# A change to a kernel

A Trainium2 kernel in raw Bass. Each change is traced through the code before it is run; then its result is given, and at the end why.

## The inputs

From the reference program:

~~~python
kernel_name = 'mk_flamingo_gated_d1_seqx_r8_808dc8'
~~~

The reference program's inputs, by name, type and shape:

~~~text
x: float32 [2, 512, 128]
ctx_1024: float32 [2, 32, 128]
g_xattn: float32 [1]
g_ffn: float32 [1]
L0_xattn_Wq: float32 [128, 128]
L0_xattn_bq: float32 [128]
L0_xattn_Wk: float32 [128, 128]
L0_xattn_bk: float32 [128]
L0_xattn_Wv: float32 [128, 128]
L0_xattn_bv: float32 [128]
L0_xattn_Wo: float32 [128, 128]
L0_ffn_Wg: float32 [8, 128]
L0_ffn_W1: float32 [8, 128, 512]
L0_ffn_b1: float32 [8, 512]
L0_ffn_W2: float32 [8, 512, 128]
L0_ffn_b2: float32 [8, 128]
~~~

## The kernel

This version passes the check below. Parts that the changes do not touch are left out, as marked.

~~~python
from contextlib import ExitStack
import concourse.bass as bass
from concourse import mybir
ALU = mybir.AluOpType
ACT = mybir.ActivationFunctionType
AX = mybir.AxisListType
F32 = mybir.dt.float32
F16 = mybir.dt.float16
I32 = mybir.dt.int32
U32 = mybir.dt.uint32
BF16 = mybir.dt.bfloat16
LN_EPS = 1e-5
# ... lines 13 to 16 left out
W_SCALE = 256.0
H_SCALE = 16.0
B2_SCALE = 256.0
def gated_block(nc, x, ctx_in, g_xattn, g_ffn, Wq, bq, Wk, bk, Wv, bv, Wo, Wg, W1, b1, W2, b2, out):
    B, N, D = x.shape
    M = ctx_in.shape[1]
    H = 16
    HD = D // H
    E, _, I = W1.shape
    P = 128
    T = N // P
    G = H * M // P
    HG = H // G
    C = I // P
    VC = HG * HD + HG
# ... lines 32 to 47 stand in the diff
        def sem(name):
            return stack.enter_context(nc.semaphore(name))
        bank = [stack.enter_context(nc.psum_tensor(f"bank{i}", [P, 512], F32)) for i in range(8)]
        ones = sb("ones", [P, P], F32)
# ... lines 52 to 56 left out
        neg_sel = sb("neg_sel", [MAX_ROWS, G, HG, M], BF16)
        expert_no = sb("expert_no", [P, E], F32)
        ident_h = sb("ident_h", [P, P], F16)
# ... lines 60 to 69 stand in the diff
        wvo_sb = sb("wvo_sb", [P, 2, D], F32)
# ... lines 71 to 77 left out
        wvT, woT, smallT = turned[:, 0:D], turned[:, D:2 * D], turned[:, C_SMALL:C_SMALL + R_ALL]
# ... lines 79 to 84 left out
        half_gate = sb("half_gate", [P, 2], F32)
# ... lines 86 to 108 left out
        p_hi = sb("p_hi", [P, B, G, N], F16)
        p_lo = sb("p_lo", [P, B, G, N], F16)
        r_den = sb("r_den", [P, B, T, G, HG], F32)
        o32 = xln
        o_hi = sb("o_hi", [P, B, N], F16)
        o_lo = sb("o_lo", [P, B, N], F16)
# ... lines 115 to 171 stand in the diff
            sem(n) for n in ("ident_done", "head_mask_done", "sel33_done", "ones33_done", "warm_done",
# ... lines 173 to 189 left out
        pv_ps, o_done, oT_ps, o_hi_done, o_lo_done, attn_ps = (
            sem(n) for n in ("pv_ps", "o_done", "oT_ps", "o_hi_done", "o_lo_done", "attn_ps"))
        zln_done, zT_ps, zT_done, rows_done = (sem(n) for n in ("zln_done", "zT_ps", "zT_done", "rows_done"))
# ... lines 193 to 205 stand in the diff
        tok = x.rearrange("b (p t) d -> p b t d", t=T)
# ... lines 207 to 222 left out
        route_bank = bank[6]
# ... lines 224 to 234 stand in the diff
        @block.sync
        def _(sp):
            sp.dma_start(wk_sb[:, :], Wk).then_inc(ld_wk, 16)
# ... lines 238 to 249 left out
            for e in range(E):
                sp.dma_start(raw1[:, e, :], W1[e]).then_inc(ld_w[e], 16)
                sp.dma_start(raw2[:, e, :].rearrange("p (c d) -> p c d", c=C),
                             W2[e].rearrange("(c p) d -> p c d", p=P)).then_inc(ld_w[e], 16)
# ... lines 254 to 294 stand in the diff
                tiles = slice(half * T // 2, (half + 1) * T // 2)
                sp.wait_ge(out_done, half + 2)
                sp.dma_start(out_tok[:, 1, tiles], out_sb[:, 1, tiles]).then_inc(stored, 16)
            sp.wait_ge(stored, 16 * 3)
        @block.gpsimd
        def _(pool):
# ... lines 301 to 327 left out
            gp.affine_select(out=neg_sel[:, :, :, :], in_=neg_sel[:, :, :, :], pattern=[[-HG, G], [-1, HG], [0, M]],
                             compare_op=ALU.not_equal, fill=-1.0, base=0, channel_multiplier=1).then_inc(pool_step, 1)
            gp.affine_select(out=group_mask[:, :, :], in_=group_mask[:, :, :], pattern=[[0, G], [-M, HG]],
                             compare_op=ALU.is_ge, fill=0.0, base=0, channel_multiplier=1).then_inc(pool_step, 1)
            rstd_of(0)
# ... lines 333 to 339 stand in the diff
                             channel_multiplier=1).then_inc(neg_sel_done, 1)
            gp.affine_select(out=group_mask[:, :, :], in_=group_mask[:, :, :], pattern=[[0, G], [M, HG]],
# ... lines 342 to 347 stand in the diff
                    raw, hi, lo = ((raw1, W1_HI, W1_LO), (raw2, W2_HI, W2_LO))[n]
                    pool.wait_ge(w_hi_act, 2 * e + n + 1)
                    gp.tensor_scalar(raw[:, e, :], raw[:, e, :], W_SCALE, 0.0, ALU.mult, ALU.add).then_inc(w_step, 1)
# ... lines 351 to 357 stand in the diff
            v_ = v32[:, :, :].rearrange("p b (h d) -> p b h d", h=H)
            gp.tensor_tensor(v_, v_, group_mask[:, :, :].rearrange("p g h -> p (g h)").unsqueeze(1).unsqueeze(3)
                             .to_broadcast(heads), ALU.mult).then_inc(v_step, 1)
# ... lines 361 to 363 left out
            gp.tensor_tensor(v_hi, v_, unit[:, :].rearrange("p (u c) -> p u c", c=HG * HD),
                             ALU.mult).then_inc(v_step, 1)
# ... lines 366 to 425 stand in the diff
            act.dma_start(ctx_sb[:, :], ctx_in.rearrange("b m d -> (b m) d")).then_inc(ld_ctx, 16)
            def halves_high(dst, b, ready, done):
                for half, cols in enumerate(HALVES):
# ... lines 429 to 432 left out
            def weights_high(e, *which):
                act.wait_ge(ld_w[e], 32)
                for n in which or range(2):
                    raw, hi = ((raw1, W1_HI), (raw2, W2_HI))[n]
                    ac.activation(wall_e[:, e, hi:hi + I], raw[:, e, :], ACT.Copy, scale=W_SCALE).then_inc(w_hi_act, 1)
# ... lines 438 to 455 left out
            def o_high(b):
                halves_high(o_hi, b, oT_ps, o_hi_done)
            def z_whole(b):
                for half, cols in enumerate(HALVES):
                    act.wait_ge(zT_ps, 2 * b + half + 1)
                    ac.copy(zT[:, b, cols], half_bank[half][:, 0:N // 2]).then_inc(zT_done, 1)
# ... lines 462 to 470 stand in the diff
                        turn_bank[m % 2][:, 0:k * P].bitcast(F16)).then_inc(turn_done, 1)
            def gelus(n):
# ... lines 473 to 485 stand in the diff
            ac.copy(wkT[:, :], wkT_bank).then_inc(wkT_done, 1)
            act.wait_ge(ctxT_ps, 1)
            ac.copy(ctxT[:, :], ctxT_bank).then_inc(ctxT_done, 1)
# ... lines 489 to 519 left out
            p_high(0, 3)
# ... lines 521 to 527 stand in the diff
            act.wait_ge(bias_col_done, 2)
            for g in range(G):
# ... lines 530 to 559 stand in the diff
            def product(out_, a_hi, a_lo, b_hi, b_lo, start=True, stop=True):
                te.matmul(out_, a_hi, b_hi, start=start, stop=False, skip_group_check=True)
                te.matmul(out_, a_hi, b_lo, start=False, stop=False, skip_group_check=True)
# ... lines 563 to 653 left out
            def attention_out(b):
                for half in range(2):
                    pe.wait_ge(o_hi_done, 2 * b + half + 1)
                    pe.wait_ge(o_lo_done, 2 * b + half + 1)
                    for u in range(2):
                        rows = slice((2 * half + u) * P, (2 * half + u + 1) * P)
# ... lines 660 to 662 left out
            def router(b):
# ... lines 664 to 681 stand in the diff
                                       pick[:, b, t, k, :].unsqueeze(1).to_broadcast([P, T - t, E]), start=False,
# ... lines 683 to 717 stand in the diff
                    t_ = product(up_bank[n % 3][:, cols], w[:, W1_HI + c * P:W1_HI + (c + 1) * P],
# ... lines 719 to 731 stand in the diff
                pe.wait_ge(lo_done, n + 1)
                for c in range(C):
# ... lines 734 to 807 left out
                less_maxima(1, g)
# ... lines 809 to 833 stand in the diff
            count = [0]
            def link(ins):
                count[0] += 1
                ins.then_inc(dve_step, 1)
                dve.wait_ge(dve_step, count[0])
# ... lines 839 to 883 left out
            def b2_low():
                dve.wait_ge(b2_hi_done, 1)
                at = wall_e[32:33, :, B2_AT:B2_AT + D]
                ve.scalar_tensor_tensor(out=at, in0=b2_sb[32:33, :, :], scalar=B2_SCALE, in1=at, op0=ALU.mult,
                                        op1=ALU.subtract).then_inc(b2_done, 1)
            def gate_constants():
                dve.wait_ge(tanh_done, 1)
                ve.tensor_scalar(half_gate[:, 0:1], tanh_g[:, 1:2], 0.5 / (H_SCALE * W_SCALE), None, ALU.mult)
                link(ve.tensor_scalar(half_gate[:, 1:2], tanh_g[:, 1:2], -0.5 / (H_SCALE * W_SCALE), None, ALU.mult))
            def p_low(b, g):
                if (b, g) in P_HI_DVE:
                    dve.wait_ge(exp_done, b * G + g + 1)
                    ve.tensor_copy(p_hi[:, b, g, :], p32[:, b, g, :]).then_inc(p_hi_dve, 1)
                    dve.wait_ge(p_hi_dve, P_HI_DVE.index((b, g)) + 1)
                else:
                    dve.wait_ge(p_hi_done, b * G + g + 1 - sum(at < (b, g) for at in P_HI_DVE))
                ve.tensor_tensor(p_lo[:, b, g, :], p32[:, b, g, :], p_hi[:, b, g, :],
                                 ALU.subtract).then_inc(p_lo_done, 1)
# ... lines 902 to 916 left out
            def residual(b):
                for half in range(2):
                    tiles = slice(2 * half, 2 * half + 2)
                    dve.wait_ge(attn_ps, 2 * b + half + 1)
                    link(ve.scalar_tensor_tensor(
                        out=x1[:, b, tiles].rearrange("p t d -> p (t d)"), in0=half_bank[half][:, 0:N // 2],
                        scalar=1.0 / (O_SCALE * WO_SCALE), in1=x_sb[:, b, tiles].rearrange("p t d -> p (t d)"),
                        op0=ALU.mult, op1=ALU.add))
                    i_ = stats_of(x1, b, 2 * half, 2 * half + 1)
# ... lines 926 to 942 stand in the diff
                wide = [P, T, K2, E]
                ve.tensor_tensor(pick[:, b, 0:T, :, :],
                                 expert_no[:, :].unsqueeze(1).unsqueeze(1).to_broadcast(wide),
                                 top8_at[:, b, :, 0:K2].unsqueeze(3).to_broadcast(wide),
                                 ALU.is_equal).then_inc(pick_done, 1)
                ve.tensor_tensor(gap[:, b, :], top8[:, b, :, 0], top8[:, b, :, 1], ALU.subtract).then_inc(gap_done, 1)
            def locate(b):
                dve.wait_ge(pick_done, b + 1)
# ... lines 951 to 982 stand in the diff
                    dve.wait_ge(down_ps, n - 2)
# ... lines 984 to 986 left out
                ve.scalar_tensor_tensor(out=h_lo[:, k, :, :], in0=h32[k][:, :, :], scalar=H_SCALE,
                                        in1=h_hi[:, k, :, :], op0=ALU.mult, op1=ALU.subtract).then_inc(lo_done, 1)
# ... lines 989 to 1013 stand in the diff
# ... lines 1014 to 1048 left out
            maxima(1, 3)
# ... lines 1050 to 1085 stand in the diff
    import numpy as np
# ... lines 1087 to 1093 left out
        args.append(nc.dram_tensor(name, a.shape, mybir.dt.from_np(a.dtype), kind="ExternalInput").ap())
# ... lines 1095 to 1098 left out
~~~

## The check

Each version is built for the chip and then run in the instruction-level simulator with its race detector on. The run must end, and the outputs must be finite and agree with the reference within bounds. A version can fail by a data race, a semaphore race, a deadlock, NaN or inf, wrong values, a read of memory that it has not written, or a refusal by the build. The simulator fills memory that was never written with NaN and refuses most reads of bytes that still belong to an earlier tile.

## Change 1, to the kernel above

~~~diff
--- before.py
+++ after.py
@@ -32,16 +32,22 @@
     BIAS_ROWS = 33
     MAX_ROWS = 32 + H
     K2 = 2
-    SPARE = (N * K2 - E) // P
+    SPARE = (B * N * K2 - E) // P
     NB = E + SPARE
-    NBLK = B * NB
+    RING = 7
+    CAP = B * N
+    CHUNKS = CAP // P
+    RW = D + 2
+    ID_AT, GATE_AT = D, D + 1
+    ON_DVE = (4, 5, 6, 7)
+    ON_POOL = (0, 1, 2, 3)
     W1_HI, W1_LO, W2_HI, W2_LO, B2_AT, B1_AT = 0, I, 2 * I, 3 * I, 4 * I, 4 * I + D
     WR = B1_AT + 2 * C
     B2_ROWS = 33
     assert (B, N, D, M, E, I) == (2, 512, 128, 32, 8, 512)
     R_WG, R_B1, R_ALL = 0, E, E + E * C
     C_SMALL = 2 * D
-    assert NB * P >= N * K2 and SPARE == 7
+    assert NB * P >= B * N * K2 and SPARE == 15 and CHUNKS == 8
     with ExitStack() as stack:
         def sb(name, shape, dt):
             return stack.enter_context(nc.sbuf_tensor(name, shape, dt))
@@ -60,10 +66,10 @@
         before = sb("before", [P, P], F16)
         ones_h = sb("ones_h", [P, P], F16)
         b2_rows = sb("b2_rows", [P, P], F16)
-        fills = sb("fills", [P, E, 4], F32)
-        spare_of = sb("spare_of", [P, E, E, 4], F32)
-        spare_end = sb("spare_end", [1, SPARE, E - 1], F32)
-        zeros = sb("zeros", [P, 2 * D], F16)
+        fills = sb("fills", [1, E, CHUNKS - 1], F32)
+        below = sb("below", [1, E, E], F32)
+        spare_no = sb("spare_no", [1, SPARE, E - 1], F32)
+        spare_next = sb("spare_next", [1, SPARE], F32)
         x_sb = sb("x_sb", [P, B, T, D], F32)
         ctx_sb = sb("ctx_sb", [B * M, D], F32)
         wk_sb = sb("wk_sb", [P, D], F32)
@@ -115,57 +121,58 @@
         x1 = sb("x1", [P, B, T, D], F32)
         zln = xln
         zT = k_bd[:, :, :, :].rearrange("p b h m -> p b (h m)")
-        rows = sb("rows", [P, B, T, 2 * D], F16)
+        rows = sb("rows", [P, B, T, K2, RW], U32)
+        rows_h, rows_f, rows_i = (rows[:, :, :, :, :].bitcast(dt) for dt in (F16, F32, I32))
         logits = sb("logits", [P, B, T, E], F32)
         top8 = sb("top8", [P, B, T, E], F32)
         top8_at = sb("top8_at", [P, B, T, E], U32)
         pick = sb("pick", [P, B, T + 1, K2, E], F16)
         gap = sb("gap", [P, B, T], F32)
         th = sb("th", [P, B, T], F32)
-        w_1 = sb("w_1", [P, B, T], F32)
-        w_2 = sb("w_2", [P, B, T], F32)
-        fuller = sb("fuller", [P, E, 4], F32)
-        spare_cnt = sb("spare_cnt", [P, E, E, 4], F32)
-        spare_at = sb("spare_at", [P, B, E], F32)
-        moved = sb("moved", [P, T, E], F32)
-        place = sb("place", [P, T, E], F32)
         picked = sb("picked", [P, T, K2, E], F32)
         inside = sb("inside", [P, T, K2], F32)
         slot = sb("slot", [P, B, T, K2], U32)
-        ends = sb("ends", [1, SPARE, E - 1], F32)
-        spare_n = sb("spare_n", [1, SPARE], F32)
-        spare_e = sb("spare_e", [1, B, SPARE], I32)
+        fuller = sb("fuller", [1, E, CHUNKS - 1], F32)
+        spares = sb("spares", [1, E], F32)
+        spares_below = sb("spares_below", [1, E, E], F32)
+        spare_first = sb("spare_first", [1, E], F32)
+        reached = sb("reached", [1, SPARE, E - 1], F32)
+        spare_expert = sb("spare_expert", [1, SPARE], F32)
+        spare_base = sb("spare_base", [1, SPARE], F32)
+        spare_chunk = sb("spare_chunk", [1, SPARE], F32)
+        spare_v = sb("spare_v", [1, SPARE], I32)
         raw1 = sb("raw1", [P, E, I], F32)
         raw2 = sb("raw2", [P, E, C * D], F32)
         wall = sb("wall", [P, E * WR // 2], U32)
-        spare_raw = sb("spare_raw", [P, SPARE * WR // 2], U32)
+        spare_raw = sb("spare_raw", [P, RING * WR // 2], U32)
         wall_e = wall[:, :].bitcast(F16).rearrange("p (e w) -> p e w", e=E)
-        spare_w = spare_raw[:, :].bitcast(F16).rearrange("p (j w) -> p j w", j=SPARE)
+        spare_w = spare_raw[:, :].bitcast(F16).rearrange("p (j w) -> p j w", j=RING)
         unit = sb("unit", [P, B * D], F32)
-        z_rows = sb("z_rows", [P, B, NB, 2 * D], F16)
-        zTb = raw1[:, :, :].rearrange("p e i -> p (e i)").bitcast(F16)[:, 0:NBLK * 2 * P].rearrange(
-            "p (n h t) -> p n h t", n=NBLK, h=2)
+        z_rows = sb("z_rows", [P, NB, RW], U32)
+        z_h, z_f, z_i = (z_rows[:, :, :].bitcast(dt) for dt in (F16, F32, I32))
+        zTb = raw1[:, :, :].rearrange("p e i -> p (e i)").bitcast(F16)[:, 0:NB * 2 * P].rearrange(
+            "p (n h t) -> p n h t", n=NB, h=2)
         h32 = [p32[:, 0, i, :].rearrange("p (c t) -> p c t", c=C) for i in range(3)]
         h_hl = p32[:, 1, 0:3, :].rearrange("p g n -> p (g n)").bitcast(F16).rearrange(
             "p (h i c t) -> p h i c t", h=2, i=3, c=C)
         h_hi, h_lo = h_hl[:, 0], h_hl[:, 1]
-        taken = [p_hi[:, b].rearrange("p g n -> p (g n)").bitcast(F32).rearrange("p (t k d) -> p t k d", t=T, k=K2)
+        taken = [p_hi[:, b].rearrange("p g n -> p (g n)").bitcast(F32).rearrange("p (k t d) -> p k t d", t=T, k=K2)
                  for b in range(B)]
-        o_blk = raw2[:, :, :].rearrange("p e i -> p (e i)")[:, 0:NBLK * D].rearrange("p (n d) -> p n d", n=NBLK)
-        half_y = p_lo[:, 0, 0:2].rearrange("p g n -> p (g n)").bitcast(F32).rearrange("p (t d) -> p t d", t=T)
+        o_blk = raw2[:, :, :].rearrange("p e i -> p (e i)")[:, 0:NB * D].rearrange("p (n d) -> p n d", n=NB)
+        half_y = [p_lo[:, b, 0:2].rearrange("p g n -> p (g n)").bitcast(F32) for b in range(B)]
         out_sb = xln
         warm = p_hi[:, 1, 0, :]
-        sent = [nc.dram_tensor(f"sent{b}", [NB * P, 2 * D], F16).ap() for b in range(B)]
-        made = [nc.dram_tensor(f"made{b}", [NB * P, D], F32).ap() for b in range(B)]
+        sent = nc.dram_tensor("sent", [E * CAP, RW], U32).ap()
+        made = nc.dram_tensor("made", [K2 * CAP + 4 * P, D], F32).ap()
         ld_x = [sem(f"ld_x{b}") for b in range(B)]
         ld_ctx, ld_wk, ld_wvo, ld_small, ld_wq, ld_bk, ld_bq, ld_bv, ld_g, ld_b2 = (
             sem(n) for n in ("ld_ctx", "ld_wk", "ld_wvo", "ld_small", "ld_wq", "ld_bk", "ld_bq", "ld_bv", "ld_g",
                              "ld_b2"))
         ld_w = [sem(f"ld_w{e}") for e in range(E)]
         stored = sem("stored")
-        pool_step, w_step, max_consts, neg_sel_done, group_mask_done, route_consts, zeros_done, b2_cleared = (
+        pool_step, w_step, max_consts, neg_sel_done, group_mask_done, route_consts, b2_cleared = (
             sem(n) for n in ("pool_step", "w_step", "max_consts", "neg_sel_done", "group_mask_done", "route_consts",
-                             "zeros_done", "b2_cleared"))
+                             "b2_cleared"))
         wkT_ps, ctxT_ps, bq33_ps, turned_ps, kT_ps, v_ps, g_ps = (
             sem(n) for n in ("wkT_ps", "ctxT_ps", "bq33_ps", "turned_ps", "kT_ps", "v_ps", "g_ps"))
         ident_done, head_mask_done, sel33_done, ones33_done, warm_done, cleared_early = (
@@ -193,13 +200,14 @@
         logits_ps, pick_done, gap_done, th_done, rank_ps, slot_done, spare_done = (
             sem(n) for n in ("logits_ps", "pick_done", "gap_done", "th_done", "rank_ps", "slot_done", "spare_done"))
         b2_hi_done, b2_done, b1_done = sem("b2_hi_done"), sem("b2_done"), sem("b1_done")
-        cleared = [sem(f"cleared{b}") for b in range(B)]
+        cleared, zeros_done, no_token, rows_twice, weighed = (
+            sem(n) for n in ("cleared", "zeros_done", "no_token", "rows_twice", "weighed"))
         scattered = [sem(f"scattered{b}") for b in range(B)]
-        z_loaded = [[sem(f"z_loaded{b}_{i}") for i in range(3)] for b in range(B)]
-        spare_loaded = [sem(f"spare_loaded{j}") for j in range(SPARE)]
-        kept = [sem(f"kept{b}") for b in range(B)]
-        gathered = [[sem(f"gathered{b}_{t}") for t in range(T)] for b in range(B)]
-        w_hi_act, w_split = sem("w_hi_act"), sem("w_split")
+        z_got = [sem(f"z_got{m}") for m in range((NB + 1) // 2)]
+        spare_loaded = [sem(f"spare_loaded{j}") for j in range(RING)]
+        put = sem("put")
+        back = [[sem(f"back{b}_{k}") for k in range(K2)] for b in range(B)]
+        w_hi_act, w_split, w_split_dve = sem("w_hi_act"), sem("w_split"), sem("w_split_dve")
         turn_ps, turn_done, up_ps, gelu_done, hi_done, lo_done, down_ps, o_kept = (
             sem(n) for n in ("turn_ps", "turn_done", "up_ps", "gelu_done", "hi_done", "lo_done", "down_ps", "o_kept"))
         out_done = sem("out_done")
@@ -224,11 +232,7 @@
         up_bank = [bank[2], bank[3], bank[7]]
         turn_bank = [bank[4], bank[0]]
         down_bank = [bank[5], bank[1]]
-        Z_LOADS = [(0, 4), (4, 8), (8, NB)]
-        STORES = [(0, 4), (4, 8), (8, 12), (12, NB)]
-        TURNS = []
-        for b in range(B):
-            TURNS += [tuple(range(b * NB + j, b * NB + min(j + 2, NB))) for j in range(0, NB, 2)]
+        TURNS = [tuple(range(j, min(j + 2, NB))) for j in range(0, NB, 2)]
         P_HI_DVE = [(0, 0), (0, 2)]
         HALVES = [slice(0, N // 2), slice(N // 2, N)]
         block = stack.enter_context(nc.Block())
@@ -254,41 +258,38 @@
             sp.wait_ge(b2_cleared, 1)
             for r in (0, 32):
                 sp.dma_start(b2_sb[r:r + 1, :, :], b2.rearrange("(a e) d -> a e d", a=1)).then_inc(ld_b2, 16)
-            sp.wait_ge(zeros_done, 1)
-            for b in range(B):
-                sp.dma_start(sent[b].rearrange("(j p) c -> p j c", p=P),
-                             zeros[:, :].unsqueeze(1).to_broadcast([P, NB, 2 * D])).then_inc(cleared[b], 16)
-            def load_rows(b):
-                sp.wait_ge(scattered[b], 16 * T * K2)
-                for i, (j0, j1) in enumerate(Z_LOADS):
-                    sp.dma_start(z_rows[:, b, j0:j1, :],
-                                 sent[b][j0 * P:j1 * P, :].rearrange("(j p) c -> p j c", p=P)).then_inc(
-                                     z_loaded[b][i], 16)
-            def load_spare(b):
-                sp.wait_ge(spare_done, b + 1)
-                if b == 0:
-                    sp.wait_ge(w_split, 2 * E)
+            sp.wait_ge(no_token, 1)
+            sp.dma_start(sent.rearrange("(p j r) c -> p j (r c)", p=P, r=4),
+                         z_rows[:, 0:4, :].rearrange("p r c -> p (r c)").unsqueeze(1).to_broadcast(
+                             [P, E * CAP // (4 * P), 4 * RW])).then_inc(cleared, 16)
+            def spare(j):
+                sp.wait_ge(spare_done, 1)
+                return sp.value_load(spare_v[0:1, j:j + 1], min_val=0, max_val=E * CHUNKS - 1)
+            def load_spare(j, v):
+                if j == 0:
                     sp.wait_ge(b2_done, 1)
                     sp.wait_ge(b1_done, 1)
-                for j in range(SPARE):
-                    e = sp.value_load(spare_e[0:1, b, j:j + 1], min_val=0, max_val=E - 1)
-                    if b:
-                        sp.wait_ge(down_ps, (b - 1) * NB + E + j + 1)
-                    sp.dma_start(spare_raw[:, j * WR // 2:(j + 1) * WR // 2],
-                                 wall[:, bass.ds(e * (WR // 2), WR // 2)]).then_inc(spare_loaded[j], 16)
-            def keep(b, *which):
-                for i in which:
-                    j0, j1 = STORES[i]
-                    sp.wait_ge(o_kept, b * NB + j1)
-                    sp.dma_start(made[b][j0 * P:j1 * P, :].rearrange("(j p) d -> p j d", p=P),
-                                 o_blk[:, b * NB + j0:b * NB + j1, :]).then_inc(kept[b], 16)
-            load_rows(0)
-            load_spare(0)
-            keep(0, 0, 1)
-            load_rows(1)
-            keep(0, 2, 3)
-            load_spare(1)
-            keep(1, 0, 1, 2, 3)
+                    sp.wait_ge(w_split, 2 * len(ON_POOL))
+                    sp.wait_ge(w_split_dve, 2 * len(ON_DVE))
+                if j >= RING:
+                    sp.wait_ge(down_ps, E + j - RING + 1)
+                sp.dma_start(spare_raw[:, (j % RING) * WR // 2:(j % RING + 1) * WR // 2],
+                             wall[:, bass.ds((v // CHUNKS) * (WR // 2), WR // 2)]).then_inc(spare_loaded[j % RING], 16)
+            def spare_rows(j, v):
+                sp.dma_start(z_rows[:, E + j, :], sent[bass.ds(v * P, P), :]).then_inc(z_got[(E + j) // 2], 16)
+            for b in range(B):
+                sp.wait_ge(scattered[b], 16 * T * K2)
+            for m in range(E // 2):
+                sp.dma_start(z_rows[:, 2 * m:2 * m + 2, :],
+                             sent.rearrange("(e r) c -> r e c", e=E)[0:P, 2 * m:2 * m + 2, :]).then_inc(z_got[m], 16)
+            for j in range(SPARE):
+                v = spare(j)
+                spare_rows(j, v)
+                load_spare(j, v)
+            sp.wait_ge(put, 16 * NB)
+            for k in range(K2):
+                sp.dma_start(taken[0][:, k], made[k * CAP:k * CAP + N, :].rearrange("(p t) d -> p t d", t=T)
+                             ).then_inc(back[0][k], 16)
             sp.wait_ge(out_done, 1)
             sp.dma_start(out_tok[:, 0], out_sb[:, 0]).then_inc(stored, 16)
             for half in range(2):
@@ -333,7 +334,6 @@
             pool.wait_ge(xln_done, 2)
             gp.memset(unit[:, :], 1.0).then_inc(pool_step, 1)
             gp.memset(b2_sb[:, :, :], 0.0).then_inc(b2_cleared, 1)
-            gp.memset(zeros[:, :], 0.0).then_inc(zeros_done, 1)
             pool.wait_ge(pool_step, 8)
             gp.affine_select(out=neg_sel[:, :, :, :], in_=neg_sel[:, :, :, :], pattern=[[-HG, G], [-1, HG], [0, M]],
                              compare_op=ALU.not_equal, fill=-1.0, base=-32,
@@ -342,6 +342,36 @@
                              compare_op=ALU.is_ge, fill=0.0, base=M - 1,
                              channel_multiplier=-1).then_inc(group_mask_done, 1)
             rstd_of(1)
+            gp.iota(rows_i[:, :, :, :, ID_AT], [[N, B], [1, T], [CAP, K2]], base=0, channel_multiplier=T,
+                    allow_small_or_imprecise_dtypes=True).then_inc(route_consts, 1)
+            pool.wait_ge(zeros_done, 1)
+            gp.iota(z_i[:, 0:4, ID_AT], [[1, 4]], base=K2 * CAP, channel_multiplier=4,
+                    allow_small_or_imprecise_dtypes=True).then_inc(no_token, 1)
+            gp.iota(spare_no[:, :, :], [[1, SPARE], [0, E - 1]], base=0, channel_multiplier=0,
+                    allow_small_or_imprecise_dtypes=True).then_inc(route_consts, 1)
+            gp.iota(spare_next[:, :], [[1, SPARE]], base=1, channel_multiplier=0,
+                    allow_small_or_imprecise_dtypes=True).then_inc(route_consts, 1)
+            pool.wait_ge(pool_step, 9)
+            gp.affine_select(out=ident_h[:, :], in_=ones[:, :], pattern=[[-1, P]], compare_op=ALU.is_equal, fill=0.0,
+                             base=0, channel_multiplier=1).then_inc(route_consts, 1)
+            gp.affine_select(out=before[:, :], in_=ones[:, :], pattern=[[1, P]], compare_op=ALU.is_gt, fill=0.0,
+                             base=0, channel_multiplier=-1).then_inc(route_consts, 1)
+            gp.memset(ones_h[:, :], 1.0).then_inc(route_consts, 1)
+            gp.memset(pick[:, :, :, :, :], 0.0).then_inc(route_consts, 1)
+            gp.iota(expert_no[:, :], [[1, E]], base=0, channel_multiplier=0,
+                    allow_small_or_imprecise_dtypes=True).then_inc(route_consts, 1)
+            gp.iota(fills[:, :, :], [[0, E], [P, CHUNKS - 1]], base=P, channel_multiplier=0,
+                    allow_small_or_imprecise_dtypes=True).then_inc(route_consts, 1)
+            gp.memset(below[:, :, :], 1.0).then_inc(pool_step, 1)
+            gp.memset(b2_rows[:, :], 0.0).then_inc(pool_step, 1)
+            gp.memset(wall_e[:, :, B2_AT:B2_AT + D], 0.0).then_inc(route_consts, 1)
+            pool.wait_ge(pool_step, 11)
+            pool.wait_ge(route_consts, 10)
+            for r in (0, 32):
+                gp.memset(b2_rows[r:r + 1, :], H_SCALE * W_SCALE / B2_SCALE).then_inc(route_consts, 1)
+            pool.wait_ge(route_consts, 12)
+            gp.affine_select(out=below[:, :, :], in_=below[:, :, :], pattern=[[1, E], [-1, E]],
+                             compare_op=ALU.is_gt, fill=0.0, base=0, channel_multiplier=0).then_inc(route_consts, 1)
             def split_weights(e, *which):
                 pool.wait_ge(ld_w[e], 32)
                 for n in which or range(2):
@@ -351,7 +381,6 @@
                     pool.wait_ge(w_step, 2 * e + n + 1)
                     gp.tensor_tensor(wall_e[:, e, lo:lo + I], raw[:, e, :], wall_e[:, e, hi:hi + I],
                                      ALU.subtract).then_inc(w_split, 1)
-            split_weights(0, 0)
             heads = [P, B, H, HD]
             pool.wait_ge(group_mask_done, 1)
             pool.wait_ge(v32_done, 1)
@@ -366,60 +395,31 @@
             pool.wait_ge(v_step, 2)
             gp.tensor_tensor(v_lo[:, :, :, :].rearrange("p b g c -> p (b g) c"), v_, v_hi,
                              ALU.subtract).then_inc(v_done, 1)
-            pool.wait_ge(pool_step, 9)
-            gp.affine_select(out=ident_h[:, :], in_=ones[:, :], pattern=[[-1, P]], compare_op=ALU.is_equal, fill=0.0,
-                             base=0, channel_multiplier=1).then_inc(route_consts, 1)
-            gp.affine_select(out=before[:, :], in_=ones[:, :], pattern=[[1, P]], compare_op=ALU.is_gt, fill=0.0,
-                             base=0, channel_multiplier=-1).then_inc(route_consts, 1)
-            gp.memset(ones_h[:, :], 1.0).then_inc(route_consts, 1)
-            gp.memset(pick[:, :, :, :, :], 0.0).then_inc(route_consts, 1)
-            gp.iota(expert_no[:, :], [[1, E]], base=0, channel_multiplier=0,
-                    allow_small_or_imprecise_dtypes=True).then_inc(route_consts, 1)
-            gp.iota(spare_end[:, :, :], [[P, SPARE], [-P, E - 1]], base=P * (E - 2), channel_multiplier=0,
-                    allow_small_or_imprecise_dtypes=True).then_inc(route_consts, 1)
-            for k in range(4):
-                gp.memset(fills[:, :, k], P * (k + 1.0) if k < 3 else -1.0).then_inc(route_consts, 1)
-            gp.memset(spare_of[:, :, :, :], float(P)).then_inc(pool_step, 1)
-            gp.memset(b2_rows[:, :], 0.0).then_inc(pool_step, 1)
-            gp.memset(wall_e[:, :, B2_AT:B2_AT + D], 0.0).then_inc(route_consts, 1)
-            pool.wait_ge(pool_step, 11)
-            pool.wait_ge(route_consts, 11)
-            for r in (0, 32):
-                gp.memset(b2_rows[r:r + 1, :], H_SCALE * W_SCALE / B2_SCALE).then_inc(route_consts, 1)
-            pool.wait_ge(route_consts, 13)
-            gp.affine_select(out=spare_of[:, :, :, :], in_=spare_of[:, :, :, :], pattern=[[1, E], [-1, E], [0, 4]],
-                             compare_op=ALU.is_gt, fill=0.0, base=0, channel_multiplier=0).then_inc(pool_step, 1)
-            pool.wait_ge(pool_step, 12)
-            gp.iota(spare_of[:, :, :, 3], [[-P // E, E], [0, E]], base=P * (E - 1) // E, channel_multiplier=0,
-                    allow_small_or_imprecise_dtypes=True).then_inc(route_consts, 1)
-            split_weights(0, 1)
+            split_weights(0)
             split_weights(1)
             pool.wait_ge(p_lo_done, G)
             split_weights(2)
+            split_weights(3)
             rstd_of(2)
-            for e in range(3, E):
-                split_weights(e)
-            def scatter(b):
-                pool.wait_ge(cleared[b], 16)
+            def scatter(b, *tiles):
+                pool.wait_ge(cleared, 16)
                 pool.wait_ge(rows_done, b + 1)
+                pool.wait_ge(rows_twice, b + 1)
                 pool.wait_ge(slot_done, b + 1)
-                for t in range(T):
+                pool.wait_ge(weighed, b + 1)
+                for t in tiles:
                     for k in range(K2):
                         gp.indirect_dma_start(
-                            sent[b], bass.IndirectOffsetOnAxis(ap=slot[:, b, t, k:k + 1], axis=0),
-                            rows[:, b, t, :], None).then_inc(scattered[b], 16)
-            def gather(b):
-                pool.wait_ge(kept[b], 16 * len(STORES))
-                for t in range(T):
-                    for k in range(K2):
-                        gp.indirect_dma_start(
-                            taken[b][:, t, k, :], None, made[b],
-                            bass.IndirectOffsetOnAxis(ap=slot[:, b, t, k:k + 1], axis=0)).then_inc(gathered[b][t], 16)
-            scatter(0)
+                            sent, bass.IndirectOffsetOnAxis(ap=slot[:, b, t, k:k + 1], axis=0),
+                            rows[:, b, t, k, :], None).then_inc(scattered[b], 16)
+            scatter(0, 0)
             rstd_of(3)
-            scatter(1)
-            gather(0)
-            gather(1)
+            scatter(0, 1, 2, 3)
+            scatter(1, 0, 1, 2, 3)
+            for n in range(NB):
+                pool.wait_ge(o_kept, n + 1)
+                gp.indirect_dma_start(made, bass.IndirectOffsetOnAxis(ap=z_rows[:, n, ID_AT:ID_AT + 1], axis=0),
+                                      o_blk[:, n, :], None).then_inc(put, 16)
         @block.scalar
         def _(act):
             ac = nc.scalar
@@ -462,9 +462,13 @@
             def router_tanh(b):
                 act.wait_ge(gap_done, b + 1)
                 ac.activation(th[:, b, :], gap[:, b, :], ACT.Tanh, scale=0.5).then_inc(th_done, 1)
+            def rows_again(b):
+                act.wait_ge(rows_done, b + 1)
+                ac.copy(rows_h[:, b, :, 1, 0:2 * D], rows_h[:, b, :, 0, 0:2 * D]).then_inc(rows_twice, 1)
             def keep_turned(m):
                 if m == 0:
-                    act.wait_ge(w_split, 2 * E)
+                    act.wait_ge(w_split, 2 * len(ON_POOL))
+                    act.wait_ge(w_split_dve, 2 * len(ON_DVE))
                 act.wait_ge(turn_ps, m + 1)
                 n, k = TURNS[m][0], len(TURNS[m])
                 ac.copy(zTb[:, n:n + k, :, :].rearrange("p n h t -> p (n h t)"),
@@ -473,13 +477,13 @@
                 act.wait_ge(up_ps, n + 1)
                 if n >= 3:
                     act.wait_ge(lo_done, n - 2)
-                b, j = divmod(n, NB)
                 for c in range(C):
-                    if j < E:
-                        bias = smallT[:, R_B1 + j * C + c:R_B1 + j * C + c + 1]
+                    if n < E:
+                        bias = smallT[:, R_B1 + n * C + c:R_B1 + n * C + c + 1]
                     else:
-                        bias = spare_w[:, j - E, B1_AT + 2 * c:B1_AT + 2 * c + 2].bitcast(F32)
-                        act.wait_ge(spare_loaded[j - E], 16 * (b + 1))
+                        turn_no, at = divmod(n - E, RING)
+                        bias = spare_w[:, at, B1_AT + 2 * c:B1_AT + 2 * c + 2].bitcast(F32)
+                        act.wait_ge(spare_loaded[at], 16 * (turn_no + 1))
                     ac.activation(h32[n % 3][:, c, :], up_bank[n % 3][:, c * P:(c + 1) * P], ACT.Gelu, bias=bias,
                                   scale=1.0 / W_SCALE).then_inc(gelu_done, 1)
             act.wait_ge(wkT_ps, 1)
@@ -521,7 +525,8 @@
             weights_high(2)
             ac.copy(wall_e[:, :, B1_AT:B1_AT + 2 * C].bitcast(F32),
                     smallT[:, R_B1:R_B1 + E * C].rearrange("p (e c) -> p e c", e=E)).then_inc(b1_done, 1)
-            weights_high(3)
+            for e in range(3, E):
+                weights_high(e)
             bias_columns(1)
             o_high(0)
             max_rows(1)
@@ -530,30 +535,33 @@
                 exponentials(1, g)
                 if g < 1:
                     p_high(1, g)
-            z_whole(0)
-            for e in (4, 5, 6, 7):
-                weights_high(e)
             for g in range(1, G):
                 p_high(1, g)
+            z_whole(0)
             act.wait_ge(ld_b2, 32)
-            act.wait_ge(route_consts, 11)
+            act.wait_ge(route_consts, 10)
             ac.activation(wall_e[0:B2_ROWS, :, B2_AT:B2_AT + D], b2_sb[:, :, :], ACT.Copy,
                           scale=B2_SCALE).then_inc(b2_hi_done, 1)
             router_tanh(0)
+            o_high(1)
+            rows_again(0)
+            z_whole(1)
+            rows_again(1)
+            router_tanh(1)
             ac.activation(gelu_first[:, :], ones[:, 0:1], ACT.Gelu)
-            o_high(1)
-            z_whole(1)
             keep_turned(0)
             gelus(0)
             keep_turned(1)
             gelus(1)
-            for n in range(2, NBLK):
+            for n in range(2, NB):
                 gelus(n)
-                if n == 4:
-                    router_tanh(1)
                 for m, blocks in enumerate(TURNS):
                     if m >= 2 and blocks[0] == n + 2:
                         keep_turned(m)
+            act.wait_ge(put, 16 * NB)
+            for k in range(K2):
+                act.dma_start(taken[1][:, k], made[k * CAP + N:(k + 1) * CAP, :].rearrange(
+                    "(p t) d -> p t d", t=T)).then_inc(back[1][k], 16)
         @block.tensor
         def _(pe):
             te = nc.tensor
@@ -664,18 +672,23 @@
                 pe.wait_ge(zT_done, 2 * (b + 1))
                 if b:
                     pe.wait_ge(slot_done, b)
-                    pe.wait_ge(spare_done, b)
                 for t in range(T):
                     t_ = te.matmul(route_bank[:, (b * T + t) * E:(b * T + t + 1) * E], zT[:, b, t * P:(t + 1) * P],
                                    smallT[:, R_WG:R_WG + E], start=True, stop=True)
                 t_.then_inc(logits_ps, 1)
             def ranks(b):
-                pe.wait_ge(route_consts, 14)
+                pe.wait_ge(route_consts, 13)
                 pe.wait_ge(pick_done, b + 1)
                 at = B * T * E + b * (T + 1) * E
+                for before_b in range(b):
+                    for t in range(T):
+                        for k in range(K2):
+                            te.matmul(route_bank[:, at:at + (T + 1) * E], ones_h[:, :],
+                                      pick[:, before_b, t, k, :].unsqueeze(1).to_broadcast([P, T + 1, E]),
+                                      start=(t == 0 and k == 0 and before_b == 0), stop=False, skip_group_check=True)
                 for k in range(K2):
-                    te.matmul(route_bank[:, at:at + (T + 1) * E], before[:, :], pick[:, b, :, k, :], start=(k == 0),
-                              stop=False, skip_group_check=True)
+                    te.matmul(route_bank[:, at:at + (T + 1) * E], before[:, :], pick[:, b, :, k, :],
+                              start=(b == 0 and k == 0), stop=False, skip_group_check=True)
                 for t in range(T):
                     for k in range(K2):
                         t_ = te.matmul(route_bank[:, at + (t + 1) * E:at + (T + 1) * E], ones_h[:, :],
@@ -683,35 +696,26 @@
                                        stop=(t == T - 1 and k == K2 - 1), skip_group_check=True)
                 t_.then_inc(rank_ps, 1)
             def turn(m):
-                b = TURNS[m][0] // NB
                 if m >= 2:
                     pe.wait_ge(turn_done, m - 1)
                 elif m == 1:
                     pe.wait_ge(zT_done, 2 * B)
+                pe.wait_ge(z_got[m], 16 if TURNS[m][0] < E else 16 * len(TURNS[m]))
                 for i, n in enumerate(TURNS[m]):
-                    j = n - b * NB
-                    for load, (j0, j1) in enumerate(Z_LOADS):
-                        if j0 == j or (i == 0 and j0 <= j < j1):
-                            pe.wait_ge(z_loaded[b][load], 16)
                     for h in range(2):
                         at = (2 * i + h) * P // 2
                         t_ = te.transpose(turn_bank[m % 2][:, at:at + P // 2].bitcast(F16),
-                                          z_rows[:, b, j, h * D:(h + 1) * D], ident_h[:, :])
+                                          z_h[:, n, h * D:(h + 1) * D], ident_h[:, :])
                 t_.then_inc(turn_ps, 1)
             def weights_of(n):
-                j = n % NB
-                return wall_e[:, j, :] if j < E else spare_w[:, j - E, :]
+                return wall_e[:, n, :] if n < E else spare_w[:, (n - E) % RING, :]
             def up(n):
-                b, j = divmod(n, NB)
-                m = [i for i, blocks in enumerate(TURNS) if n in blocks][0]
-                pe.wait_ge(turn_done, m + 1)
+                pe.wait_ge(turn_done, n // 2 + 1)
                 if n >= 3:
                     pe.wait_ge(gelu_done, C * (n - 2))
-                if j < E:
-                    if b == 0:
-                        pe.wait_ge(w_split, 2 * j + 1)
-                else:
-                    pe.wait_ge(spare_loaded[j - E], 16 * (b + 1))
+                if n >= E:
+                    turn_no, at = divmod(n - E, RING)
+                    pe.wait_ge(spare_loaded[at], 16 * (turn_no + 1))
                 w = weights_of(n)
                 for c in range(C):
                     cols = slice(c * P, (c + 1) * P)
@@ -719,13 +723,10 @@
                                  w[:, W1_LO + c * P:W1_LO + (c + 1) * P], zTb[:, n, 0, :], zTb[:, n, 1, :])
                 t_.then_inc(up_ps, 1)
             def down(n):
-                b, j = divmod(n, NB)
                 if n >= 2:
                     pe.wait_ge(o_kept, n - 1)
                 if n == 0:
                     pe.wait_ge(b2_done, 1)
-                if b == 0 and j < E:
-                    pe.wait_ge(w_split, 2 * j + 2)
                 w = weights_of(n)
                 out_ = down_bank[n % 2][:, 0:D]
                 te.matmul(out_, b2_rows[:, :], w[:, B2_AT:B2_AT + D], start=True, stop=False, skip_group_check=True)
@@ -809,25 +810,24 @@
             scores_transposed(1, 2, 3)
             transpose_halves(0, zln, zln_done, zT_ps)
             router(0)
+            values(1)
             ranks(0)
-            values(1)
             transpose_halves(1, o32, o_done, oT_ps)
             attention_out(1)
             transpose_halves(1, zln, zln_done, zT_ps)
+            router(1)
+            ranks(1)
             turn(0)
             up(0)
             turn(1)
             up(1)
-            router(1)
-            for n in range(NBLK):
+            for n in range(NB):
                 for m, blocks in enumerate(TURNS):
                     if m >= 2 and blocks[0] == n + 3:
                         turn(m)
-                if n + 2 < NBLK:
+                if n + 2 < NB:
                     up(n + 2)
                 down(n)
-                if n == 2:
-                    ranks(1)
         @block.vector
         def _(dve):
             ve = nc.vector
@@ -926,17 +926,18 @@
                 moments_of(b, i_)
             def split_rows(b):
                 dve.wait_ge(zln_done, 2 * (b + 1))
-                link(ve.tensor_copy(rows[:, b, :, 0:D], zln[:, b]))
-                ve.tensor_tensor(rows[:, b, :, D:2 * D], zln[:, b], rows[:, b, :, 0:D],
+                link(ve.tensor_copy(rows_h[:, b, :, 0, 0:D], zln[:, b]))
+                ve.tensor_tensor(rows_h[:, b, :, 0, D:2 * D], zln[:, b], rows_h[:, b, :, 0, 0:D],
                                  ALU.subtract).then_inc(rows_done, 1)
-            def choose(b):
-                dve.wait_ge(route_consts, 14)
+            def read_logits(b):
+                dve.wait_ge(route_consts, 13)
                 dve.wait_ge(logits_ps, b + 1)
                 at = b * T * E
                 link(ve.tensor_copy(logits[:, b].rearrange("p t e -> p (t e)"), route_bank[:, at:at + T * E]))
                 for t in range(T):
                     i_ = ve.max(top8[:, b, t, :], logits[:, b, t, :])
                 link(i_)
+            def choose(b):
                 for t in range(T):
                     i_ = ve.max_index(top8_at[:, b, t, :], top8[:, b, t, :], logits[:, b, t, :])
                 link(i_)
@@ -951,32 +952,41 @@
                 dve.wait_ge(rank_ps, b + 1)
                 at = B * T * E + b * (T + 1) * E
                 rank = route_bank[:, at:at + T * E].rearrange("p (t e) -> p t e", t=T)
-                total = route_bank[:, at + T * E:at + (T + 1) * E]
-                link(ve.tensor_tensor(fuller[:, :, :], total.unsqueeze(2).to_broadcast([P, E, 4]), fills[:, :, :],
-                                      ALU.is_gt))
-                link(ve.tensor_tensor(spare_cnt[:, :, :, :].rearrange("p e f k -> p e (f k)"),
-                                      fuller[:, :, :].rearrange("p e k -> p (e k)").unsqueeze(1).to_broadcast(
-                                          [P, E, E * 4]),
-                                      spare_of[:, :, :, :].rearrange("p e f k -> p e (f k)"), ALU.mult))
-                link(ve.tensor_reduce(spare_at[:, b, :], spare_cnt[:, :, :, :].rearrange("p e f k -> p e (f k)"),
-                                      AX.X, ALU.add))
-                link(ve.scalar_tensor_tensor(out=moved[:, :, :], in0=rank, scalar=float(P),
-                                             in1=spare_at[:, b, :].unsqueeze(1).to_broadcast([P, T, E]),
-                                             op0=ALU.is_ge, op1=ALU.mult))
-                link(ve.tensor_tensor(place[:, :, :], moved[:, :, :], rank, ALU.add))
                 link(ve.tensor_tensor(picked[:, :, :, :], pick[:, b, 0:T, :, :],
-                                      place[:, :, :].unsqueeze(2).to_broadcast([P, T, K2, E]), ALU.mult))
+                                      rank.unsqueeze(2).to_broadcast([P, T, K2, E]), ALU.mult))
                 link(ve.tensor_reduce(inside[:, :, :], picked[:, :, :, :], AX.X, ALU.add))
-                ve.scalar_tensor_tensor(out=slot[:, b], in0=top8_at[:, b, :, 0:K2], scalar=float(P),
+                ve.scalar_tensor_tensor(out=slot[:, b], in0=top8_at[:, b, :, 0:K2], scalar=float(CAP),
                                         in1=inside[:, :, :], op0=ALU.mult, op1=ALU.add).then_inc(slot_done, 1)
-                link(ve.tensor_tensor(ends[:, :, :], spare_at[0:1, b, 1:E].unsqueeze(1).to_broadcast(
-                    [1, SPARE, E - 1]), spare_end[:, :, :], ALU.is_le))
-                link(ve.tensor_reduce(spare_n[:, :], ends[:, :, :], AX.X, ALU.add))
-                ve.tensor_copy(spare_e[:, b, :], spare_n[:, :]).then_inc(spare_done, 1)
             def weigh(b):
                 dve.wait_ge(th_done, b + 1)
-                ve.tensor_scalar(w_1[:, b, :], th[:, b, :], 1.0, half_gate[:, 0:1], ALU.add, ALU.mult)
-                link(ve.tensor_scalar(w_2[:, b, :], th[:, b, :], -1.0, half_gate[:, 1:2], ALU.add, ALU.mult))
+                ve.tensor_scalar(rows_f[:, b, :, 0, GATE_AT], th[:, b, :], 1.0, half_gate[:, 0:1], ALU.add, ALU.mult)
+                ve.tensor_scalar(rows_f[:, b, :, 1, GATE_AT], th[:, b, :], -1.0, half_gate[:, 1:2], ALU.add,
+                                 ALU.mult).then_inc(weighed, 1)
+            def list_spares():
+                at = B * T * E + (B - 1) * (T + 1) * E
+                total = route_bank[0:1, at + T * E:at + (T + 1) * E]
+                link(ve.tensor_tensor(fuller[:, :, :], total.unsqueeze(2).to_broadcast([1, E, CHUNKS - 1]),
+                                      fills[:, :, :], ALU.is_gt))
+                link(ve.tensor_reduce(spares[:, :], fuller[:, :, :], AX.X, ALU.add))
+                link(ve.tensor_tensor(spares_below[:, :, :], spares[:, :].unsqueeze(1).to_broadcast([1, E, E]),
+                                      below[:, :, :], ALU.mult))
+                link(ve.tensor_reduce(spare_first[:, :], spares_below[:, :, :], AX.X, ALU.add))
+                first = spare_first[:, 1:E].unsqueeze(1).to_broadcast([1, SPARE, E - 1])
+                link(ve.tensor_tensor(reached[:, :, :], first, spare_no[:, :, :], ALU.is_le))
+                link(ve.tensor_reduce(spare_expert[:, :], reached[:, :, :], AX.X, ALU.add))
+                link(ve.tensor_tensor(reached[:, :, :], reached[:, :, :], first, ALU.mult))
+                link(ve.tensor_reduce(spare_base[:, :], reached[:, :, :], AX.X, ALU.max))
+                link(ve.tensor_tensor(spare_chunk[:, :], spare_next[:, :], spare_base[:, :], ALU.subtract))
+                link(ve.tensor_scalar(spare_chunk[:, :], spare_chunk[:, :], CHUNKS - 1.0, None, ALU.min))
+                ve.scalar_tensor_tensor(out=spare_v[:, :], in0=spare_expert[:, :], scalar=float(CHUNKS),
+                                        in1=spare_chunk[:, :], op0=ALU.mult, op1=ALU.add).then_inc(spare_done, 1)
+            def split_weights(e):
+                for n in range(2):
+                    raw, hi, lo = ((raw1, W1_HI, W1_LO), (raw2, W2_HI, W2_LO))[n]
+                    dve.wait_ge(w_hi_act, 2 * e + n + 1)
+                    ve.scalar_tensor_tensor(out=wall_e[:, e, lo:lo + I], in0=raw[:, e, :], scalar=W_SCALE,
+                                            in1=wall_e[:, e, hi:hi + I], op0=ALU.mult,
+                                            op1=ALU.subtract).then_inc(w_split_dve, 1)
             def split_hidden(n):
                 dve.wait_ge(gelu_done, C * (n + 1))
                 if n >= 3:
@@ -989,25 +999,22 @@
             def keep_out(n):
                 dve.wait_ge(down_ps, n + 1)
                 if n == 0:
-                    dve.wait_ge(w_split, 2 * E)
-                ve.tensor_copy(o_blk[:, n, :], down_bank[n % 2][:, 0:D]).then_inc(o_kept, 1)
-            def finish(b):
-                halves = ((0, 1), (2, 3))
-                for tiles in halves:
-                    for t in tiles:
-                        dve.wait_ge(gathered[b][t], 16 * K2)
-                        i_ = ve.scalar_tensor_tensor(out=half_y[:, t, :], in0=taken[b][:, t, 0, :],
-                                                     scalar=w_1[:, b, t:t + 1], in1=x1[:, b, t, :], op0=ALU.mult,
-                                                     op1=ALU.add)
-                    link(i_)
-                    for t in tiles:
-                        i_ = ve.scalar_tensor_tensor(out=out_sb[:, b, t, :], in0=taken[b][:, t, 1, :],
-                                                     scalar=w_2[:, b, t:t + 1], in1=half_y[:, t, :], op0=ALU.mult,
-                                                     op1=ALU.add)
-                    if b or tiles == halves[1]:
-                        i_.then_inc(out_done, 1)
+                    dve.wait_ge(w_split, 2 * len(ON_POOL))
+                    dve.wait_ge(w_split_dve, 2 * len(ON_DVE))
+                ve.tensor_scalar(o_blk[:, n, :], down_bank[n % 2][:, 0:D], z_f[:, n, GATE_AT:GATE_AT + 1], None,
+                                 ALU.mult).then_inc(o_kept, 1)
+            def finish(b, *parts):
+                dve.wait_ge(back[b][0], 16)
+                link(ve.tensor_tensor(half_y[b], taken[b][:, 0].rearrange("p t d -> p (t d)"),
+                                      x1[:, b].rearrange("p t d -> p (t d)"), ALU.add))
+                dve.wait_ge(back[b][1], 16)
+                for t0, t1 in parts:
+                    ve.tensor_tensor(out_sb[:, b, t0:t1].rearrange("p t d -> p (t d)"),
+                                     taken[b][:, 1, t0:t1].rearrange("p t d -> p (t d)"),
+                                     half_y[b][:, t0 * D:t1 * D], ALU.add).then_inc(out_done, 1)
             ve.memset(warm, 0.5).then_inc(warm_done, 1)
             ve.memset(neg_sel[:, :, :, :], 0.0).then_inc(cleared_early, 1)
+            ve.memset(z_f[:, 0:4, :], 0.0).then_inc(zeros_done, 1)
             dve.wait_ge(ld_x[0], 16)
             moments_of(0, stats_of(x_sb, 0, *range(T)))
             dve.wait_ge(kT_ps, 1)
@@ -1050,36 +1057,35 @@
             split_maxima(1)
             residual(0)
             normalise(zln, x1, 0, B + 1, zln_done)
-            split_rows(0)
-            p_low(1, 0)
+            for g in range(G):
+                p_low(1, g)
+            read_logits(0)
             choose(0)
-            locate(0)
-            p_low(1, 1)
-            p_low(1, 2)
-            p_low(1, 3)
-            gate_constants()
-            b2_low()
-            weigh(0)
             normalise_heads(1, 0)
             normalise_heads(1, 1)
+            split_rows(0)
+            gate_constants()
             o_low(1)
+            locate(0)
+            weigh(0)
             residual(1)
             normalise(zln, x1, 1, B + 2, zln_done)
             split_rows(1)
-            for n in range(NBLK):
+            read_logits(1)
+            choose(1)
+            locate(1)
+            weigh(1)
+            list_spares()
+            for e in ON_DVE:
+                split_weights(e)
+            b2_low()
+            for n in range(NB):
                 split_hidden(n)
-                if n == 1:
-                    choose(1)
-                if n == 3:
-                    locate(1)
-                if n == 5:
-                    weigh(1)
-                if n == NB + 10:
-                    finish(0)
                 if n:
                     keep_out(n - 1)
-            keep_out(NBLK - 1)
-            finish(1)
+            keep_out(NB - 1)
+            finish(0, (0, T))
+            finish(1, (0, T // 2), (T // 2, T))
 INS = ["x", "ctx_1024", "g_xattn", "g_ffn", "L0_xattn_Wq", "L0_xattn_bq", "L0_xattn_Wk", "L0_xattn_bk", "L0_xattn_Wv",
        "L0_xattn_bv", "L0_xattn_Wo", "L0_ffn_Wg", "L0_ffn_W1", "L0_ffn_b1", "L0_ffn_W2", "L0_ffn_b2"]
 def kernel(**inputs):
~~~

### Trace

1. The hunks, in order.
 - Constants: `SPARE` covers both batches, `NB` becomes 23, with `RING = 7`, `CAP = 1024`, `CHUNKS = 8`, `RW = 130`.
 - Buffers: `rows` and `z_rows` become U32 rows carrying an id and a gate. `fills`, `below` and the `spare_*` tiles change. `taken`, `o_blk`, `half_y` and `zTb` are re-cut. `sent` is [8192,130], `made` is [2560,128].
 - Semaphores: `cleared`, `zeros_done`, `no_token`, `rows_twice`, `weighed`, `z_got`, `spare_loaded`, `put`, `back`, `w_split_dve`.
 - SP: one clearing DMA, a row and weight load per block, a load of batch 0's results.
 - Pool: constants move earlier, weights 0–3 are split, then scatters to `sent` and `made`.
 - ACT: `weights_high` 3–7 move earlier, `rows_again` is new, and it loads batch 1's results.
 - PE: `ranks(1)` adds batch 0's counts; turn, up and down run over 23 blocks.
 - DVE: `list_spares`, `split_weights` for 4–7, the gate multiply in `keep_out`, a new `finish`.

2. Counts and space. (2048 − 8)//128 = 15, so NB = 23, as the assert demands. Per partition `rows` grows from 4096 to 8320 bytes, while `z_rows` falls from 15360 to 11960. Removing `spare_of`, `spare_cnt`, `zeros`, `moved` and `place` frees 2816 more. The new small tiles add roughly 1.4 KiB, so there is no net growth. `zTb` and `o_blk` each take 11776 of 16384 bytes.

3. Pool constants. Do waits of 10 and 13 on `route_consts` match? The increments are row ids 1, `spare_no` 2, `spare_next` 3, `ident_h` 4, `before` 5, `ones_h` 6, `pick` 7, `expert_no` 8, `fills` 9, `wall_e` 10. `pool.wait_ge(route_consts, 10)` then gates two `b2_rows` memsets (12), and the wait for 12 gates `below` (13). `pool_step` gains `below` and `b2_rows`, from 9 to 11. Every prefix is closed by a gate.

4. Clearing `sent`. DVE zeroes `z_f[:, 0:4, :]`; Pool waits `zeros_done`, writes ids 2048+4p+r and increments `no_token`; SP waits on it. The destination is 128 × 16 × (4·130), which is all 8192 rows. Scatters wait `cleared`, and SP overwrites `z_rows` only after the scatters, so the source is not reused early. No cell of `sent` is left unwritten.

5. Row contents. The id is 512b + t + 1024k + 4p, matching `"(p t) d"`. In F16, columns 0–255 hold hi and lo; U32 columns 128 and 129 hold id and gate. k=0 comes from DVE (`rows_done`), k=1 from ACT's `rows_again` (`rows_twice`), the gates from `weighed`, the ids from Pool before its wait for 10. `scatter` waits on all of them. Its calls are tile 0, then 1–3, then batch 1's 0–3: eight DMAs per batch, equal to `16 * T * K2`.

6. Ranks. For b=1 the first ones-matmul has `start` at t=k=0 and covers all 40 columns with batch 0's counts. The `before` matmuls then have start=False and add. Does clearing bits in bank 6 harm other data? The Trainium skill's PSUM page says `first_mm` clears bits, not data, and no other group is open. `router(1)` waits `slot_done` 1, after DVE's reads for batch 0. `ranks(1)` waits `pick_done` 2, after the linked copy of the logits. `list_spares` follows `locate(1)`'s wait on `rank_ps` 2. No bank is shared in time.

7. Spare list. `below` keeps f < e, so `spare_first` is an exclusive prefix sum. The count of e ≥ 1 with first ≤ j is the owner, and the max of reached·first is its base. With spares (2,0,1,...) first is 0,2,2,3..., j=0 gives expert 0 chunk 1, j=2 gives expert 2 chunk 1. The tail falls on expert 7 past its filled chunks, capped at 7, so v ≤ 63. Row v·128 + 128 ≤ 8192. An excess block only reads empty rows, or repeats chunk 7 with equal results.

8. Loads. `z_got[0..3]` take one DMA each, wait 16. `z_got[4]` takes j=0,1, wait 32; `z_got[11]` takes j=14 alone, wait 16. `load_spare(7)` waits `down_ps` 9, so block 8 is finished with ring slot 0. Block 22 waits `spare_loaded[0]` ≥ 48. Each earlier increment was consumed before the reload.

9. Does SP's interleaving of waits and row loads deadlock? At n=13 PE runs `turn(8)`, which needs rows j=8 and 9. Row 9 sits behind `load_spare(8)`, which waits `down_ps` 10; downs through 12 are already issued and need nothing of `turn(8)`. At n=19, `turn(11)` needs j=14, behind `load_spare(13)` at `down_ps` 15. Both progress.

10. Deadlock across engines earlier. `scatter(0, 0)` precedes `rstd_of(3)` on Pool. It needs `rows_again(0)` (ACT, after `o_high(1)` and before `z_whole(1)`) and `weigh(0)` (DVE, before `residual(1)`). `router_tanh(0)` needs `choose(0)`, before `normalise_heads(1, 0)`. `o_low(1)` needs `o_high(1)`, which needs DVE's `normalise_heads(1, ...)`, earlier. `locate(0)` needs `ranks(0)`, issued before those transposes. Nothing needs batch 1 before `rstd_of(3)`. The bodies of `rstd_of` and `values` are left out.

11. Weight overlays. Pool raises `w_split` to 8 for e=0–3, DVE `w_split_dve` to 8 for 4–7. `keep_turned(0)`, `keep_out(0)` and `load_spare(0)` wait for both. The low halves follow the high ones through `w_hi_act`. `up(n)` drops its `w_split` wait but waits `turn_done`, which ACT raises only after both. Closed.

12. Gate and id reads. DVE reads `z_f[:, n, GATE_AT]` with no direct wait on `z_got`. `down_ps` n+1 follows `up(n)` and the turn whose PE wait covered the load, so the order is transitive. Pool reads the id after `o_kept`. Trash rows have gate 0 and zero data, so they are finite.

13. `made`. The 23 scatters are unordered among themselves. Real ids are unique, so rows 0–2047 are written completely. Trash ids repeat: a 128-row chunk of `sent` spans 2 p values × 16 j × 4 r, hence only 8 distinct ids, and spare blocks can repeat the same ones. The Trainium skill's DMA page warns that with a repeated index one write lands. Rows 2048–2559 are never read, so values are safe. These are nevertheless unordered writes to the same DRAM bytes. Whether the detector compares indirect row addresses is not settled by the printed code; the earlier kernel's eight unordered scatters per `sent[b]` hit distinct rows.

14. Tail. SP and ACT wait `put` 16·23 before reading `made`. Batch 0 takes rows k·1024 to +512, batch 1 the rest. `taken[b]` is 4096 bytes of `p_hi[:, b]`, laid out k, t, d; its PE readers finished before `put`. `finish` waits `back` per k, links `half_y`, and raises `out_done` to 1, 2, 3 as SP expects.

15. Weighing. Counts, shapes, aliases and waits close. The riskiest access is the scatter to `made` with repeated trash ids, closed for values by the loads that stop at row `K2 * CAP`. The remaining doubt is a race report on those rows, or a builder limit on `v // CHUNKS`. A pass is forecast, with a data race as the runner-up.

Verdict before the run: it passes the check (chance of passing: 71 in 100).

### Result

The version passed the check. It also gave the right result on a Trainium2 chip.

## Why change 1 passed

A near version failed with a data race:

~~~text
RaceCondition: Single-core race (core 0)
WRITE(made) without proper synchronization with prior op WRITE(made) that updates put to 96, but this WRITE only waited on put >= 0. Both are SDMA packets (numbered per (queue, engine) ring, over the whole run, in the order their producers registered them): prior is packets on SWDGE queue 0 (qPoolDynamic) engines 9,10,11,12,13,14,15 (#21 on engine 0); current is packet #23 on SWDGE queue 0 (qPoolDynamic) engine 15: one is a single packet on engine 15 and the other is sprayed over several engines, of which that one is not known to move, alone, the bytes both touch, so no ring position is credit [cut]
[cut]
~~~

From that version to this one (the hunks that bear on the fault; 3 others are left out):

~~~diff
--- before.py
+++ after.py
@@ -150,5 +150,5 @@
         unit = sb("unit", [P, B * D], F32)
         z_rows = sb("z_rows", [P, NB, RW], U32)
-        z_h, z_f = (z_rows[:, :, :].bitcast(dt) for dt in (F16, F32))
+        z_h, z_f, z_i = (z_rows[:, :, :].bitcast(dt) for dt in (F16, F32, I32))
         zTb = raw1[:, :, :].rearrange("p e i -> p (e i)").bitcast(F16)[:, 0:NB * 2 * P].rearrange(
             "p (n h t) -> p n h t", n=NB, h=2)
@@ -164,5 +164,5 @@
         warm = p_hi[:, 1, 0, :]
         sent = nc.dram_tensor("sent", [E * CAP, RW], U32).ap()
-        made = nc.dram_tensor("made", [1 + K2 * CAP, D], F32).ap()
+        made = nc.dram_tensor("made", [K2 * CAP + 4 * P, D], F32).ap()
         ld_x = [sem(f"ld_x{b}") for b in range(B)]
         ld_ctx, ld_wk, ld_wvo, ld_small, ld_wq, ld_bk, ld_bq, ld_bv, ld_g, ld_b2 = (
@@ -259,5 +259,5 @@
             for r in (0, 32):
                 sp.dma_start(b2_sb[r:r + 1, :, :], b2.rearrange("(a e) d -> a e d", a=1)).then_inc(ld_b2, 16)
-            sp.wait_ge(zeros_done, 1)
+            sp.wait_ge(no_token, 1)
             sp.dma_start(sent.rearrange("(p j r) c -> p j (r c)", p=P, r=4),
                          z_rows[:, 0:4, :].rearrange("p r c -> p (r c)").unsqueeze(1).to_broadcast(
@@ -343,6 +343,9 @@
                              channel_multiplier=-1).then_inc(group_mask_done, 1)
             rstd_of(1)
-            gp.iota(rows_i[:, :, :, :, ID_AT], [[N, B], [1, T], [CAP, K2]], base=1, channel_multiplier=T,
+            gp.iota(rows_i[:, :, :, :, ID_AT], [[N, B], [1, T], [CAP, K2]], base=0, channel_multiplier=T,
                     allow_small_or_imprecise_dtypes=True).then_inc(route_consts, 1)
+            pool.wait_ge(zeros_done, 1)
+            gp.iota(z_i[:, 0:4, ID_AT], [[1, 4]], base=K2 * CAP, channel_multiplier=4,
+                    allow_small_or_imprecise_dtypes=True).then_inc(no_token, 1)
             gp.iota(spare_no[:, :, :], [[1, SPARE], [0, E - 1]], base=0, channel_multiplier=0,
                     allow_small_or_imprecise_dtypes=True).then_inc(route_consts, 1)
~~~

The easiest place to break is the 23 Pool scatters into `made`. Each waits only for its own block in `o_kept`, so nothing orders one scatter against another, and in this kernel every block's unfilled rows are written somewhere too.

In the near version `sent` was cleared with rows whose id was zero. Real ids began at 1, so all padding rows of all blocks wrote `made` row 0. Its message reports exactly WRITE(made) against a prior WRITE(made) with `put` at 96, that is after the sixth scatter; the shared row is likely row 0, since the message does not name it.

The passing version puts an id in the cleared rows: `gp.iota(z_i[:, 0:4, ID_AT], [[1, 4]], base=K2 * CAP, channel_multiplier=4`, released to SP by `sp.wait_ge(no_token, 1)`. The clearing DMA gives partition p 64 consecutive rows of `sent`, so a 128-row chunk spans two p values. Chunk v therefore holds only ids 2048+8v to 2048+8v+7, and no other chunk holds those ids. Real ids stay unique in 0–2047, and `made` has 512 rows past them.

The deciding rule comes from the message and the code: unordered scatters must write disjoint rows. Duplicates inside one scatter remain. The Trainium skill's DMA page says indices must be unique within one DMA, and that of a repeated one one write lands; no later read touches those rows, so here the values are safe.

The trace in hindsight. Step 13 decided it, but incompletely. It found 8 ids per chunk and missed that chunks are disjoint, so "These are nevertheless unordered writes to the same DRAM bytes" is false for blocks on different chunks. Between blocks, rows repeat only if chunk 63 is listed twice, which needs `spare_base` for expert 7 below 8; the code does not exclude that and the printed results do not show it.

Step 2: "The new small tiles add roughly 1.4 KiB" is false; they total 2164 bytes, replacing 860 bytes of small tiles not in its removed list. The sum still shrinks, by 688 bytes.

The result settles step 15's doubts for this input: no race report, and `v // CHUNKS` builds. Step 10 rested on left-out bodies of `rstd_of` and `values`. Its "Nothing needs batch 1 before `rstd_of(3)`" is too broad: `scatter(0, 0)` waits for `rows_again(0)`, which stands behind `o_high(1)` on ACT and so behind batch 1's heads. What the printed order supports is that it needs nothing from `normalise(zln, x1, 1, B + 2, zln_done)` or later.

Step 1 is loose in two places: `weights_high(3)` keeps its place and only 4–7 move earlier, and SP's weight load per block is made only for the 15 spare blocks, while the first eight blocks take four row loads.

To carry over. When several unordered indirect scatters share a destination and padding rows also carry an index, work out which padding ids each scatter can hold and check that they are disjoint between scatters, not only that nobody reads them.
